# Two graph-attention layers, each with a top-2 expert feed-forward

A Trainium2 kernel in Tile, and a series of changes to it. Each change is traced through the code, then its result is given.

The kernel walks two layers in blocks of 512 rows: `attend` and `route` are generators whose stages the main loop advances with `a(...)` and `r(...)`, one stage per call unless a count is given. Routing picks two experts per row and scatters the normalised rows into per-expert `lists`, and a part's last block pads every list (`fill_up`), plans the remaining slots (`rests`) and restarts `base[l]` at a rounded place. The `Slots` object fetches slots of up to 256 rows, runs the expert matmuls on TensorE and scatters the results, into `res` for layer 0 and as adds into `out` for layer 1. Tile inserts the semaphores; `unordered` removes dependencies inside a named group except those listed in `keep`, so the order in which stages are traced decides which list writes wait for which.

## The inputs

The reference program's inputs, by name, type and shape:

~~~text
x: float32 [128, 64, 256]
adj: int32 [128, 64, 64]
L0_gnn_W: float32 [256, 256]
L0_gnn_a: float32 [512, 1]
L0_ffn_router_w: float32 [8, 256]
L0_ffn_w1: float32 [8, 256, 256]
L0_ffn_b1: float32 [8, 256]
L0_ffn_w2: float32 [8, 256, 256]
L0_ffn_b2: float32 [8, 256]
L1_gnn_W: float32 [256, 256]
L1_gnn_a: float32 [512, 1]
L1_ffn_Wg: float32 [256, 8]
L1_ffn_bg: float32 [8]
L1_ffn_bias: float32 [8]
L1_ffn_W1: float32 [8, 256, 512]
L1_ffn_b1: float32 [8, 512]
L1_ffn_W2: float32 [8, 512, 256]
L1_ffn_b2: float32 [8, 256]
~~~

## The kernel

This version passes the check below.

~~~python
from contextlib import ExitStack, nullcontext
import concourse.bass as bass
import concourse.tile as tile
from concourse import mybir
from concourse.masks import make_identity, make_upper_triangular
from concourse._compat import with_exitstack
F32 = mybir.dt.float32
I32 = mybir.dt.int32
AF = mybir.ActivationFunctionType
ALU = mybir.AluOpType
AX = mybir.AxisListType
SP = mybir.EngineType.SP
ORDERED = {SP, mybir.EngineType.PE, mybir.EngineType.DVE, mybir.EngineType.Activation}
P = 128
NG = 64
D = 256
KD = D // P
E = 8
TT = 4
TB = TT * P
NEG_BIG = 9000000000000000.0
LN_EPS = 1e-5
ALPHA = 0.2
SL = 256
ST = SL // P
ROW = [D + 2, D + 4]
META = D
@with_exitstack
def adj_ffn_kernel(
    ctx: ExitStack,
    tc: tile.TileContext,
    x: bass.AP,
    adj: bass.AP,
    gnn_w: list,
    gnn_a: list,
    router: list,
    w1: list,
    b1: list,
    w2: list,
    b2: list,
    bg: bass.AP,
    gbias: bass.AP,
    out: bass.AP,
):
    nc = tc.nc
    N = x.shape[0]
    NT = N // P
    NB = N // TB
    CUT = NB // 2 + 1
    CAP = N + 2 * SL
    SB = 2 * TB // SL
    FIRST = 3
    LAG = 2
    LATE = 2
    SR = SB * LAG
    SF = SR + E - 1
    KS = (2 * LAG + 2) * SB // 2
    HC = [w.shape[2] // P for w in w1]
    O2 = [KD * h * P for h in HC]
    OB2 = [o + h * D for o, h in zip(O2, HC)]
    OB1 = [o + D for o in OB2]
    WC = [o + h for o, h in zip(OB1, HC)]
    const = ctx.enter_context(tc.tile_pool(name="const", bufs=1))
    work = ctx.enter_context(tc.tile_pool(name="work", bufs=3))
    small = ctx.enter_context(tc.tile_pool(name="small", bufs=2))
    slot = ctx.enter_context(tc.tile_pool(name="slot", bufs=2))
    ps_c = ctx.enter_context(tc.tile_pool(name="ps_c", bufs=2, space=bass.MemoryType.PSUM))
    ps_s = ctx.enter_context(tc.tile_pool(name="ps_s", bufs=1, space=bass.MemoryType.PSUM))
    x_t = x.rearrange("(b t p) d -> b p t d", t=TT, p=P)
    adj_t = adj.rearrange("(b t p) j -> b p t j", t=TT, p=P)
    out_t = out.rearrange("(b t p) d -> b p t d", t=TT, p=P)
    def dram(name, shape):
        return nc.dram_tensor(name, shape, F32, kind="Internal").ap()
    lists = [dram(f"lists{l}", (E * CAP + E * SL, ROW[l])) for l in range(2)]
    bcat = [dram(f"bcat{l}", (E, P, D + HC[l])) for l in range(2)]
    mid = dram("mid", (N, D))
    res = [dram(f"res{i}", (2 * N, D)) for i in range(2)]
    mid_t = mid.rearrange("(b t p) d -> b p t d", t=TT, p=P)
    res_t = [r.rearrange("(b t p k) d -> b p t (k d)", t=TT, p=P, k=2) for r in res]
    sums_t = [mid_t, out_t]
    def part(b):
        return int(b >= CUT)
    ident = const.tile([P, P], F32, name="ident")
    make_identity(nc, ident)
    imod = const.tile([P, NG], F32, name="imod")
    nc.gpsimd.tensor_tensor(imod, ident[:, 0:NG], ident[:, NG : 2 * NG], ALU.add)
    same = const.tile([P, P], F32, name="same")
    nc.gpsimd.memset(same, 0.0)
    for g in range(2):
        r = slice(g * NG, (g + 1) * NG)
        nc.gpsimd.memset(same[r, r], 1.0)
    nhalf = const.tile([P, TT], F32, name="nhalf")
    nc.gpsimd.memset(nhalf, -0.5)
    before = const.tile([P, P], F32, name="before")
    make_upper_triangular(nc, before, 1.0, diag=False)
    ones = const.tile([P, P], F32, name="ones")
    nc.gpsimd.memset(ones, 1.0)
    order = const.tile([P, E], F32, name="order")
    eidx = const.tile([P, 2 * E + 1], F32, name="eidx")
    start = const.tile([P, E], F32, name="start")
    upto = const.tile([P, E, E], F32, name="upto")
    nc.gpsimd.memset(upto, 0.0)
    for e in range(E):
        nc.gpsimd.memset(order[:, e : e + 1], float(E - e))
        nc.gpsimd.memset(start[:, e : e + 1], float(e * CAP))
        nc.gpsimd.memset(upto[:, e, 0 : e + 1], 1.0)
    for e in range(2 * E + 1):
        nc.gpsimd.memset(eidx[:, e : e + 1], float(e))
    pad = const.tile([P, ST, ROW[1]], F32, name="pad")
    nc.gpsimd.memset(pad, 0.0)
    nc.gpsimd.memset(pad[:, :, META : META + 1], float(2 * N))
    nc.gpsimd.memset(pad[:, :, META + 1 : META + 2], -1.0)
    pT_bd = [const.tile([P, TT, P], F32, name=f"pT_bd{i}") for i in range(3)]
    for t in pT_bd:
        nc.gpsimd.memset(t, 0.0)
    gw, av = [], []
    def load_gw(l):
        gw.append(const.tile([P, KD, D + 2], F32, name=f"gw{l}"))
        av.append(const.tile([P, KD, 2], F32, name=f"av{l}"))
        nc.sync.dma_start(
            out=gw[l][:, :, 0:D], in_=gnn_w[l].rearrange("(k p) f -> p k f", p=P)
        )
        nc.sync.dma_start(out=av[l], in_=gnn_a[l])
    def make_gw(l):
        wt = work.tile([P, KD, D], F32, tag="xt", name=f"wt{l}", bufs=2)
        for o in range(KD):
            pt = ps_c.tile([P, D], F32, tag="a", name=f"pwt{l}_{o}")
            for k in range(KD):
                nc.tensor.transpose(
                    pt[:, k * P : (k + 1) * P], gw[l][:, k, o * P : (o + 1) * P], ident
                )
            nc.scalar.copy(wt[:, o, :], pt)
        for k in range(KD):
            pa = ps_c.tile([P, 2], F32, tag="a", name=f"pa{l}_{k}")
            for o in range(KD):
                nc.tensor.matmul(
                    pa,
                    lhsT=wt[:, o, k * P : (k + 1) * P],
                    rhs=av[l][:, o, :],
                    start=(o == 0),
                    stop=(o == KD - 1),
                )
            nc.scalar.copy(gw[l][:, k, D : D + 2], pa)
    rw = [const.tile([P, KD, E], F32, name=f"rw{l}") for l in range(2)]
    gb2 = const.tile([P, 2, E], F32, name="gb2")
    def load_router():
        for l in range(2):
            nc.sync.dma_start(out=rw[l], in_=router[l].rearrange("(k p) e -> p k e", p=P))
        nc.sync.dma_start(out=gb2[:, 0, :], in_=bg.partition_broadcast(P))
        nc.sync.dma_start(out=gb2[:, 1, :], in_=gbias.partition_broadcast(P))
    def counted(name, shape, pattern, base, mult):
        ti = work.tile(shape, I32, tag="ee", name=f"{name}_i")
        nc.gpsimd.iota(ti, pattern=pattern, base=base, channel_multiplier=mult)
        t = const.tile(shape, F32, name=name)
        nc.vector.tensor_copy(t, ti)
        return t
    def gather_biases(l):
        tb = work.tile([P, E, D + HC[l]], F32, tag="yb", name=f"tb{l}", bufs=2)
        nc.sync.dma_start(
            out=tb[:, :, 0:D],
            in_=b2[l].rearrange("e d -> (e d)").partition_broadcast(P).rearrange(
                "p (e d) -> p e d", e=E
            ),
        )
        nc.sync.dma_start(out=tb[:, :, D : D + HC[l]], in_=b1[l])
        if l == 0:
            nc.vector.tensor_scalar(tb[:, :, 0:D], tb[:, :, 0:D], -2.0, None, ALU.add)
        return tb
    def put_biases(l, tb):
        nc.sync.dma_start(out=bcat[l].rearrange("e p d -> p e d"), in_=tb)
    def ln_stats(xb, name):
        st = small.tile([P, TT, 6], F32, tag="st", name=f"st_{name}")
        mv = small.tile([P, TT, 2], F32, tag="mv", name=f"mv_{name}", bufs=4)
        for t in range(TT):
            nc.vector.bn_stats(st[:, t, :], xb[:, t, :])
            nc.vector.bn_aggr(mv[:, t, :], st[:, t, :])
        ve = small.tile([P, TT], F32, tag="ve", name=f"ve_{name}")
        nc.vector.tensor_scalar(ve, mv[:, :, 1], LN_EPS, None, ALU.add)
        rs = small.tile([P, TT], F32, tag="rs", name=f"rs_{name}", bufs=4)
        nc.gpsimd.tensor_tensor(rs, ve, nhalf, ALU.pow)
        return mv, rs
    def ln_apply(xb, stats, outs, name):
        mv, rs = stats
        nb = small.tile([P, TT], F32, tag="nb", name=f"nb_{name}", bufs=4)
        nc.vector.scalar_tensor_tensor(nb, mv[:, :, 0], -1.0, rs, ALU.mult, ALU.mult)
        for t in range(TT):
            nc.scalar.activation(
                outs(t), xb[:, t, :], AF.Identity, bias=nb[:, t : t + 1], scale=rs[:, t : t + 1]
            )
        return nb
    def transposed(src, tag, ptag, name, both):
        xt = work.tile([P, KD, TB], F32, tag=tag, name=f"xt_{name}", bufs=2)
        for k in range(KD):
            pt = ps_c.tile([P, TB], F32, tag=ptag, name=f"pt_{name}_{k}")
            for t in range(TT):
                nc.tensor.transpose(
                    pt[:, t * P : (t + 1) * P], src[:, t, k * P : (k + 1) * P], ident
                )
            if k % 2 == 0 and not both:
                nc.vector.tensor_copy(xt[:, k, :], pt)
            else:
                nc.scalar.copy(xt[:, k, :], pt)
        return xt
    def attend(l, b, blk):
        name = f"g{l}_{b}"
        xs, yb, ai = blk["in"]
        for i in range(2):
            for t in range(TT * l * i // 2, TT * l * (i + 1) // 2):
                for k in range(2):
                    nc.vector.scalar_tensor_tensor(
                        xs[:, t, :],
                        yb[:, t, k * D : (k + 1) * D],
                        cs[:, b * TT + t, k : k + 1],
                        xs[:, t, :],
                        ALU.mult,
                        ALU.add,
                    )
            yield
        stats = ln_stats(xs, name)
        m = work.tile([P, TT, NG], F32, tag="cap", name=f"cap_{name}")
        nc.gpsimd.tensor_scalar(m, ai, 0.0, -NEG_BIG, ALU.is_le, ALU.mult)
        yield
        xn = work.tile([P, TT, D], F32, tag="xn", name=f"xn_{name}", bufs=2)
        ln_apply(xs, stats, lambda t: xn[:, t, :], name)
        yield
        xt = transposed(xn, "xt", "a", name, l == 0 and b < FIRST)
        yield
        wh = work.tile([P, TT, D + 2], F32, tag="wh", name=f"wh_{name}")
        for t in range(TT):
            pw = ps_c.tile([P, D + 2], F32, tag="a", name=f"pw_{name}_{t}")
            for k in range(KD):
                nc.tensor.matmul(
                    pw,
                    lhsT=xt[:, k, t * P : (t + 1) * P],
                    rhs=gw[l][:, k, :],
                    start=(k == 0),
                    stop=(k == KD - 1),
                )
            nc.scalar.copy(wh[:, t, :], pw)
        yield
        sm2 = work.tile([P, TT, NG], F32, tag="sm2", name=f"sm2_{name}")
        nc.vector.tensor_tensor(
            sm2,
            imod.unsqueeze(1).to_broadcast([P, TT, NG]),
            wh[:, :, D + 1 : D + 2].to_broadcast([P, TT, NG]),
            ALU.mult,
        )
        yield
        pe = ps_c.tile([P, TT, NG], F32, tag="a", name=f"pe_{name}")
        nc.tensor.matmul(pe, lhsT=same, rhs=sm2, start=True, stop=False)
        nc.tensor.matmul(
            pe,
            lhsT=ident,
            rhs=wh[:, :, D : D + 1].to_broadcast([P, TT, NG]),
            start=False,
            stop=True,
        )
        ee = work.tile([P, TT, NG], F32, tag="ee", name=f"ee_{name}")
        if l == 1:
            nc.scalar.copy(ee, pe)
            nc.vector.scalar_tensor_tensor(ee, ee, ALPHA, ee, ALU.mult, ALU.max)
            nc.vector.tensor_tensor(ee, ee, m, ALU.add)
        else:
            nc.vector.tensor_tensor(ee, pe, m, ALU.add)
        mx = small.tile([P, TT], F32, tag="emx", name=f"emx_{name}")
        nc.vector.tensor_reduce(mx, ee, AX.X, ALU.max, negate=True)
        sm = small.tile([P, TT], F32, tag="esm", name=f"esm_{name}")
        for t in range(TT):
            nc.scalar.activation(
                ee[:, t, :], ee[:, t, :], AF.Exp, bias=mx[:, t : t + 1],
                accum_out=sm[:, t : t + 1],
            )
        yield
        rc = small.tile([P, TT], F32, tag="erc", name=f"erc_{name}")
        nc.vector.reciprocal(rc, sm)
        nc.vector.tensor_tensor(ee, ee, rc.unsqueeze(2).to_broadcast([P, TT, NG]), ALU.mult)
        yield
        pp = ps_c.tile([NG, TT, P], F32, tag="a", name=f"pp_{name}")
        for t in range(TT):
            nc.tensor.transpose(pp[:, t, :], ee[:, t, :], ident)
        pT = pT_bd[(NB * l + b) % 3]
        nc.vector.tensor_copy(pT[0:NG, :, 0:NG], pp[:, :, 0:NG])
        nc.scalar.copy(pT[NG:P, :, NG:P], pp[:, :, NG:P])
        yield
        po, ex = [], []
        for h in range(TT // 2):
            po.append(ps_c.tile([P, 2, D], F32, tag="a", name=f"po_{name}_{h}"))
            for j in range(2):
                nc.tensor.matmul(
                    po[h][:, j, :],
                    lhsT=pT[:, 2 * h + j, :],
                    rhs=wh[:, 2 * h + j, 0:D],
                    start=True,
                    stop=True,
                )
            ex.append(work.tile([P, 2, D], F32, tag="ex", name=f"ex_{name}_{h}"))
            nc.scalar.activation(ex[h], po[h], AF.Exp)
        yield
        xb = work.tile([P, TT, D], F32, tag="xb", name=f"xb_{name}")
        blk["xb"] = xb
        rs = [slice(2 * h, 2 * h + 2) for h in range(TT // 2)]
        for h, r in enumerate(rs):
            nc.vector.scalar_tensor_tensor(xb[:, r, :], po[h], 0.0, xs[:, r, :], ALU.max, ALU.add)
        yield
        for h, r in enumerate(rs):
            nc.vector.scalar_tensor_tensor(
                xb[:, r, :], ex[h], 1.0, xb[:, r, :], ALU.min, ALU.add
            )
    def largest(lg, name):
        mx = small.tile([P, TT], F32, tag="mx", name=f"mx_{name}", bufs=4)
        nc.vector.tensor_reduce(mx, lg, AX.X, ALU.max)
        eq = small.tile([P, TT, E], F32, tag="eq", name=f"eq_{name}")
        nc.vector.tensor_tensor(
            eq, lg, mx.unsqueeze(2).to_broadcast([P, TT, E]), ALU.is_equal
        )
        nc.vector.tensor_tensor(
            eq, eq, order.unsqueeze(1).to_broadcast([P, TT, E]), ALU.mult
        )
        mo = small.tile([P, TT], F32, tag="mo", name=f"mo_{name}", bufs=4)
        nc.vector.tensor_reduce(mo, eq, AX.X, ALU.max)
        oh = small.tile([P, TT, E], F32, tag="oh", name=f"oh_{name}", bufs=4)
        nc.vector.tensor_tensor(
            oh, eq, mo.unsqueeze(2).to_broadcast([P, TT, E]), ALU.is_equal
        )
        return mx, mo, oh
    cs = const.tile([P, NT, 2], F32, name="cs")
    base = [start, start]
    done = [None, None]
    written = [[], []]
    filled = [[], []]
    summed = []
    def unordered(group, ins, keep=()):
        tc.declare_no_dep(
            ins.ins, group=group, keep=[i.ins for i in keep], reason="different rows"
        )
        tc.add_to_no_dep_group(group, ins.ins)
    def route(l, b, blk):
        name = f"r{l}_{b}"
        xb = blk["xb"]
        stats = ln_stats(xb, name)
        yield
        tn = work.tile([P, TT, ROW[1]], F32, tag="tn", name=f"tn_{name}")
        nb = ln_apply(xb, stats, lambda t: tn[:, t, 0:D], name)
        if l == 0:
            rs1 = small.tile([P, TT], F32, tag="rs1", name=f"rs1_{name}")
            nc.vector.tensor_scalar(rs1, stats[1], 1.0, None, ALU.add)
        yield
        tT = transposed(tn, "tT", "r", name, l == 0 and b < FIRST)
        yield
        pl = ps_c.tile([P, TT, E], F32, tag="r", name=f"pl_{name}")
        for t in range(TT):
            for k in range(KD):
                nc.tensor.matmul(
                    pl[:, t, :],
                    lhsT=tT[:, k, t * P : (t + 1) * P],
                    rhs=rw[l][:, k, :],
                    start=(k == 0),
                    stop=(k == KD - 1),
                )
        lg = small.tile([P, TT, E], F32, tag="lg", name=f"lg_{name}")
        if l == 0:
            nc.vector.tensor_copy(lg, pl)
        else:
            nc.vector.tensor_tensor(lg, pl, gb2[:, 0:1, :].to_broadcast([P, TT, E]), ALU.add)
            nc.vector.tensor_tensor(lg, lg, gb2[:, 1:2, :].to_broadcast([P, TT, E]), ALU.add)
        m1, o1, oh1 = largest(lg, f"{name}a")
        if l == 0:
            for t in range(TT):
                nc.scalar.activation(
                    xb[:, t, :], xb[:, t, :], AF.Identity, bias=nb[:, t : t + 1],
                    scale=rs1[:, t : t + 1],
                )
        ins = nc.scalar.dma_start(out=sums_t[l][b], in_=xb)
        if l == 1:
            unordered("sums", ins)
            summed.append(ins)
        yield
        l2 = small.tile([P, TT, E], F32, tag="l2", name=f"l2_{name}")
        nc.vector.scalar_tensor_tensor(l2, oh1, -1e30, lg, ALU.mult, ALU.add)
        m2, o2, oh2 = largest(l2, f"{name}b")
        mm = small.tile([P, TT, E], F32, tag="mm", name=f"mm_{name}")
        nc.vector.tensor_tensor(mm, oh1, oh2, ALU.add)
        q = small.tile([P, TT], F32, tag="q", name=f"q_{name}")
        nc.vector.tensor_tensor(q, m2, m1, ALU.subtract)
        yield
        nc.scalar.activation(q, q, AF.Exp)
        yield
        r = slice(b * TT, (b + 1) * TT)
        c1 = small.tile([P, TT], F32, tag="c1", name=f"c1_{name}")
        nc.vector.tensor_scalar(c1, q, 1.0, None, ALU.add)
        nc.vector.tensor_scalar(
            tn[:, :, META + 1 : META + 2], o1.unsqueeze(2), -1.0, float(E), ALU.mult, ALU.add
        )
        if l == 0:
            nc.vector.tensor_copy(tn[:, :, META : META + 1], token2[:, r].unsqueeze(2))
            w1st, w2nd, less = cs[:, r, 0:1], cs[:, r, 1:2], 0.0
        else:
            nc.vector.tensor_copy(tn[:, :, META : META + 1], token[:, r].unsqueeze(2))
            w1st, w2nd, less = tn[:, :, META + 2 : META + 3], tn[:, :, META + 3 : META + 4], 1.0
        nc.vector.reciprocal(w1st, c1.unsqueeze(2))
        nc.vector.scalar_tensor_tensor(
            w2nd, q.unsqueeze(2), less, w1st, ALU.subtract, ALU.mult
        )
        yield
        pn = ps_c.tile([P, 2, TT * E], F32, tag="r", name=f"pn_{name}")
        mf = mm.rearrange("p t e -> p (t e)")
        nc.tensor.matmul(pn[:, 0, :], lhsT=before, rhs=mf, start=True, stop=True)
        nc.tensor.matmul(pn[:, 1, :], lhsT=ones, rhs=mf, start=True, stop=True)
        at = small.tile([P, TT + 1, E], F32, tag="at", name=f"at_{name}", bufs=3)
        nc.vector.tensor_copy(at[:, 0, :], base[l])
        for t in range(TT):
            nc.vector.tensor_tensor(
                at[:, t + 1, :], at[:, t, :], pn[:, 1, t * E : (t + 1) * E], ALU.add
            )
        base[l] = at[:, TT, :]
        ps = small.tile([P, TT, E], F32, tag="ps", name=f"ps_{name}")
        nc.vector.tensor_tensor(
            ps, pn[:, 0, :].rearrange("p (t e) -> p t e", e=E), at[:, 0:TT, :], ALU.add
        )
        pos = small.tile([P, 2, TT], F32, tag="pos", name=f"pos_{name}")
        for k, oh in enumerate((oh1, oh2)):
            nc.vector.tensor_tensor(oh, oh, ps, ALU.mult)
            nc.vector.tensor_reduce(pos[:, k, :], oh, AX.X, ALU.add)
        ix = small.tile([P, 2, TT], I32, tag="ix", name=f"ix_{name}")
        nc.vector.tensor_copy(ix, pos)
        yield
        wr = []
        for t in range(TT):
            for k in range(2):
                late = l == 1 and b >= NB - LATE
                if late and len(wr) in (2, 5):
                    yield
                with tc.issue_after(slots.last[-1].ins) if late else nullcontext():
                    ins = nc.gpsimd.indirect_dma_start(
                        out=lists[l],
                        out_offset=bass.IndirectOffsetOnAxis(ap=ix[:, k, t : t + 1], axis=0),
                        in_=tn[:, t, 0 : ROW[l]],
                        in_offset=None,
                    )
                unordered(f"lists{l}", ins, keep=filled[l])
                wr.append(ins)
        written[l].append(wr)
        yield
        if b - (CUT if b >= CUT and l == 0 else 0) >= LAG:
            slots.take(l, b, SB, plan(l, f"p{l}_{b}", SB))
        if b == NB - 1 or (l == 0 and b == CUT - 1):
            bi = small.tile([P, E], I32, tag="bi", name=f"bi{l}_{b}")
            nc.vector.tensor_copy(bi, base[l])
            yield
            for e, at in zip(range(0, E, 2), rests(l, f"p{l}_{b}r")):
                fill_up(l, bi, range(e, e + 2))
                yield
            slots.take(l, b, SF, (*at, sum(written[l], [])), True)
    def fill_up(l, bi, es):
        wr = []
        for e in es:
            r = nc.values_load(
                bi[0:1, e : e + 1], engines=[SP], min_val=0, max_val=E * CAP - SL,
                skip_runtime_bounds_check_because="a list ends within its room",
            )
            ins = nc.sync.dma_start(
                out=lists[l][bass.ds(r, SL), :].rearrange("(t p) d -> p t d", p=P),
                in_=pad[:, :, 0 : ROW[l]],
            )
            unordered(f"lists{l}", ins)
            wr.append(ins)
        written[l].append(wr)
        filled[l].extend(wr)
    def waiting(lf, name):
        gt = small.tile([P, E, KS], F32, tag="gt", name=f"gt_{name}")
        nc.vector.tensor_tensor(
            gt,
            lf.unsqueeze(2).to_broadcast([P, E, KS]),
            steps.unsqueeze(1).to_broadcast([P, E, KS]),
            ALU.is_gt,
        )
        ns = small.tile([P, E], F32, tag="ns", name=f"ns_{name}", bufs=3)
        nc.vector.tensor_reduce(ns, gt, AX.X, ALU.add)
        return ns
    def summed_up(out, ns, name):
        cu = small.tile([P, E, E], F32, tag="cu", name=f"cu_{name}")
        nc.vector.tensor_tensor(cu, upto, ns.unsqueeze(1).to_broadcast([P, E, E]), ALU.mult)
        nc.vector.tensor_reduce(out, cu, AX.X, ALU.add)
    def took(l, ns, name):
        du = small.tile([P, E + 1], F32, tag="du", name=f"du2_{name}", bufs=3)
        nc.vector.tensor_copy(du[:, E : E + 1], done[l][:, E : E + 1])
        nc.vector.tensor_tensor(du[:, 0:E], done[l][:, 0:E], ns, ALU.add)
        done[l] = du
    def plan(l, name, n):
        if done[l] is None:
            du = small.tile([P, E + 1], F32, tag="du", name=f"du_{name}", bufs=3)
            nc.vector.tensor_scalar(du, eidx[:, 0 : E + 1], float(CAP // SL), None, ALU.mult)
            done[l] = du
        lf = small.tile([P, E], F32, tag="lf", name=f"lf_{name}")
        nc.vector.scalar_tensor_tensor(lf, done[l][:, 0:E], -float(SL), base[l], ALU.mult, ALU.add)
        nc.vector.tensor_scalar(lf, lf, float(SL - 1), None, ALU.subtract)
        ns = waiting(lf, name)
        cum = small.tile([P, E], F32, tag="cum", name=f"cum_{name}")
        summed_up(cum, ns, name)
        ge = small.tile([P, n, E], F32, tag="ge", name=f"ge_{name}")
        nc.vector.tensor_tensor(
            ge,
            cum.unsqueeze(1).to_broadcast([P, n, E]),
            snum[:, 0:n].unsqueeze(2).to_broadcast([P, n, E]),
            ALU.is_le,
        )
        es = small.tile([P, SF], F32, tag="es", name=f"es_{name}", bufs=5)
        nc.vector.tensor_reduce(es[:, 0:n], ge, AX.X, ALU.add)
        pv = small.tile([P, E], F32, tag="pv", name=f"pv_{name}")
        nc.vector.tensor_tensor(pv, cum, ns, ALU.subtract)
        w = small.tile([P, E], F32, tag="w", name=f"w_{name}")
        nc.vector.tensor_tensor(w, done[l][:, 0:E], pv, ALU.subtract)
        nc.vector.tensor_tensor(
            ge,
            eidx[:, 0:E].unsqueeze(1).to_broadcast([P, n, E]),
            es[:, 0:n].unsqueeze(2).to_broadcast([P, n, E]),
            ALU.is_equal,
        )
        nc.vector.tensor_tensor(ge, ge, w.unsqueeze(1).to_broadcast([P, n, E]), ALU.mult)
        us = small.tile([P, SF], F32, tag="us", name=f"us_{name}")
        nc.vector.tensor_reduce(us[:, 0:n], ge, AX.X, ALU.add)
        tab = small.tile([P, 2, SF], I32, tag="tab", name=f"tab_{name}", bufs=5)
        nc.vector.tensor_tensor(tab[:, 0, 0:n], us[:, 0:n], snum[:, 0:n], ALU.add)
        nc.vector.tensor_scalar(tab[:, 1, 0:n], es[:, 0:n], float(E - 1), None, ALU.min)
        tk = small.tile([P, E], F32, tag="tk", name=f"tk_{name}")
        nc.vector.tensor_scalar(tk, pv, -1.0, float(n), ALU.mult, ALU.add)
        nc.vector.scalar_tensor_tensor(tk, tk, 0.0, ns, ALU.max, ALU.min)
        took(l, tk, name)
        return es, tab, sum(written[l], [])
    def rests(l, name):
        lf = small.tile([P, E], F32, tag="lf", name=f"lf_{name}")
        nc.vector.scalar_tensor_tensor(lf, done[l][:, 0:E], -float(SL), base[l], ALU.mult, ALU.add)
        ns = waiting(lf, name)
        nc.vector.tensor_scalar(lf, lf, float(P), None, ALU.subtract)
        pairs = waiting(lf, f"{name}p")
        cc = small.tile([P, 2 * E], F32, tag="cc", name=f"cc_{name}", bufs=1)
        nc.vector.tensor_scalar(cc[:, 0:E], pairs, 2.0, None, ALU.mult)
        nc.vector.tensor_tensor(cc[:, E : 2 * E], ns, pairs, ALU.subtract)
        yield
        cum = small.tile([P, 2 * E], F32, tag="cum2", name=f"cum_{name}", bufs=1)
        summed_up(cum[:, 0:E], cc[:, 0:E], f"{name}p")
        summed_up(cum[:, E : 2 * E], cc[:, E : 2 * E], name)
        nc.vector.tensor_scalar(
            cum[:, E : 2 * E], cum[:, E : 2 * E], cum[:, E - 1 : E], None, ALU.add
        )
        np_ = small.tile([P, 1], F32, tag="np", name=f"np_{name}", bufs=1)
        nc.vector.tensor_scalar(np_, cum[:, E - 1 : E], 0.5, None, ALU.mult)
        at = small.tile([P, SF], F32, tag="hat", name=f"hat_{name}", bufs=1)
        nc.vector.scalar_tensor_tensor(at, sful, np_, snum, ALU.min, ALU.add)
        yield
        ge = work.tile([P, SF, 2 * E + 1], F32, tag="ee", name=f"ge_{name}")
        nc.vector.tensor_tensor(
            ge[:, :, 0 : 2 * E],
            cum.unsqueeze(1).to_broadcast([P, SF, 2 * E]),
            at.unsqueeze(2).to_broadcast([P, SF, 2 * E]),
            ALU.is_le,
        )
        vs = small.tile([P, SF], F32, tag="vs", name=f"vs_{name}", bufs=1)
        nc.vector.tensor_reduce(vs, ge[:, :, 0 : 2 * E], AX.X, ALU.add)
        yield
        w = small.tile([P, 2 * E + 1], F32, tag="w2", name=f"w_{name}", bufs=1)
        nc.vector.tensor_tensor(w[:, 0 : 2 * E], cc, cum, ALU.subtract)
        for i in range(2):
            wi = w[:, i * E : (i + 1) * E]
            nc.vector.scalar_tensor_tensor(wi, done[l][:, 0:E], 2.0, wi, ALU.mult, ALU.add)
        nc.vector.tensor_tensor(w[:, E : 2 * E], w[:, E : 2 * E], cc[:, 0:E], ALU.add)
        nc.vector.tensor_scalar(
            w[:, 2 * E : 2 * E + 1], done[l][:, E : E + 1], 2.0, -2.0 * SR, ALU.mult, ALU.add
        )
        nc.vector.tensor_tensor(
            ge,
            eidx.unsqueeze(1).to_broadcast([P, SF, 2 * E + 1]),
            vs.unsqueeze(2).to_broadcast([P, SF, 2 * E + 1]),
            ALU.is_equal,
        )
        nc.vector.tensor_tensor(
            ge, ge, w.unsqueeze(1).to_broadcast([P, SF, 2 * E + 1]), ALU.mult
        )
        us = small.tile([P, SF], F32, tag="us", name=f"us_{name}")
        nc.vector.tensor_reduce(us, ge, AX.X, ALU.add)
        tab = small.tile([P, 2, SF], I32, tag="tab", name=f"tab_{name}", bufs=5)
        nc.vector.tensor_tensor(tab[:, 0, :], us, at, ALU.add)
        es = small.tile([P, SF], F32, tag="es", name=f"es_{name}", bufs=5)
        nc.vector.tensor_scalar(es, vs, float(E), -float(E), ALU.is_ge, ALU.mult)
        nc.vector.tensor_tensor(es, es, vs, ALU.add)
        nc.vector.tensor_scalar(tab[:, 1, :], es, float(E - 1), None, ALU.min)
        took(l, ns, name)
        bu = small.tile([P, E], F32, tag="bu", name=f"bu_{name}")
        nc.vector.tensor_scalar(bu, done[l][:, 0:E], float(SL), None, ALU.mult)
        base[l] = bu
        yield es, tab
    def fetch(sl, name):
        l, rows = sl["l"], P if sl["rest"] else SL
        xg = slot.tile([P, ST, ROW[1]], F32, tag="xg", name=f"xg_{name}", bufs=8)
        for s, r in sl["of"]:
            n = (r.stop - r.start) * P
            u = nc.values_load(
                sl["tab"][0:1, 0, s : s + 1], engines=[SP], min_val=0,
                max_val=(E * CAP + E * SL - n) // rows,
                skip_runtime_bounds_check_because="the plan's places are within the lists",
            )
            ins = nc.sync.dma_start(
                out=xg[:, r, 0 : ROW[l]],
                in_=lists[l][bass.ds(u * rows, n), :].rearrange("(t p) d -> p t d", p=P),
            )
            unordered(f"lists{l}", ins, keep=sl["filled"])
        return xg
    class Slots:
        def __init__(self):
            self.all = []
            self.need = []
            self.nf = self.nw = self.nx = self.nh = self.ny = 0
            self.limit = 0
            self.ready = None
            self.last = []
        def take(self, l, b, n, plan, rest=False):
            es, tab, ins = plan
            slots = [[(s, slice(0, ST))] for s in range(SR if rest else n)]
            if rest:
                for i, s in enumerate(range(SR, n, ST)):
                    of = [(s + t, slice(t, t + 1)) for t in range(min(ST, n - s))]
                    k = (ST + 1) * i + ST if l == 0 else 2 * i + 1 if len(of) > 1 else len(slots)
                    slots.insert(k, of)
            for of in slots:
                self.all.append(
                    {"l": l, "of": of, "es": es, "tab": tab, "filled": ins, "wc": [],
                     "part": part(b), "sums": list(summed), "rest": rest,
                     "st": of[-1][1].stop}
                )
                self.need.extend((len(self.all) - 1, s) for s, _ in of)
        def fetch(self):
            self.limit = self.nf
            while self.nf < min(len(self.all), self.ny + 8):
                sl = self.all[self.nf]
                sl["xg"] = fetch(sl, f"s{self.nf}")
                self.nf += 1
        def weights(self):
            k, s = self.need[self.nw]
            sl = self.all[k]
            l = sl["l"]
            e = nc.values_load(
                sl["tab"][0:1, 1, s : s + 1], engines=[SP], min_val=0, max_val=E - 1,
                skip_runtime_bounds_check_because="the plan's experts are below E",
            )
            wc = slot.tile([P, WC[l]], F32, tag="wc", name=f"wc_s{self.nw}", bufs=4)
            self.nw += 1
            nc.sync.dma_start(
                out=wc[:, 0 : O2[l]].rearrange("p (k f) -> p k f", k=KD),
                in_=w1[l][bass.ds(e, 1), :, :].rearrange("o (k p) f -> p (o k) f", p=P),
            )
            nc.sync.dma_start(
                out=wc[:, O2[l] : OB2[l]].rearrange("p (k f) -> p k f", k=HC[l]),
                in_=w2[l][bass.ds(e, 1), :, :].rearrange("o (k p) f -> p (o k) f", p=P),
            )
            nc.sync.dma_start(
                out=wc[:, OB2[l] : WC[l]],
                in_=bcat[l][bass.ds(e, 1), :, :].rearrange("o p f -> (o p) f"),
            )
            sl["wc"].append(wc)
        def ahead(self):
            used = sum(len(sl["of"]) for sl in self.all[: self.ny])
            while self.nw < min(used + 4, len(self.need)):
                self.weights()
        def x(self):
            k = self.nx
            if k == min(self.limit, self.nf) or k > self.nh + 1:
                return
            self.nx += 1
            sl = self.all[k]
            self.ahead()
            xg = sl["xg"]
            px = ps_s.tile([P, KD, SL], F32, bufs=4, tag="hy", name=f"px_s{k}")
            st, rest, whole = sl["st"], sl["rest"], len(sl["of"]) == 1
            for c in range(KD):
                for t in range(st):
                    nc.tensor.transpose(
                        px[:, c, t * P : (t + 1) * P], xg[:, t, c * P : (c + 1) * P], ident
                    )
            xT = slot.tile([P, KD, SL], F32, tag="xT", name=f"xT_s{k}")
            nc.vector.tensor_copy(xT[:, :, 0 : st * P], px[:, :, 0 : st * P])
            sl["xT"] = xT
            to = slot.tile([P, ST], I32, tag="to", name=f"to_s{k}", bufs=8)
            sl["to"] = to[:, 0:st]
            at, first, s = xg[:, 0:st, META], xg[:, 0:st, META + 1], sl["of"][0][0]
            if whole:
                ne, by = first, sl["es"][:, s : s + 1]
            else:
                ne, by = slot.tile([P, ST], F32, tag="ne", name=f"ne_s{k}"), 0.0
                nc.vector.tensor_tensor(ne, first, sl["es"][:, s : s + ST], ALU.not_equal)
            if sl["l"] == 0:
                nc.vector.scalar_tensor_tensor(sl["to"], ne, by, at, ALU.not_equal, ALU.add)
                return
            if rest:
                sl["place"] = place[:, 0:st] if whole else place[:, 0:1].to_broadcast([P, ST])
                free = slot.tile([P, ST], F32, tag="free", name=f"free_s{k}")
                nc.vector.tensor_tensor(free[:, 0:st], at, sl["place"], ALU.subtract)
                le = slot.tile([P, ST, SL], F32, tag="le", name=f"le_s{k}", bufs=1)
                for _, r in sl["of"]:
                    n = (r.stop - r.start) * P
                    for t in range(r.start, r.stop):
                        nc.vector.tensor_scalar(
                            le[:, t, 0:n], places[:, 0:n], free[:, t : t + 1], None, ALU.is_ge
                        )
                sl["le"] = le
            else:
                nc.vector.tensor_copy(sl["to"], at)
            cf = slot.tile([P, ST], F32, tag="cf", name=f"cf_s{k}", bufs=6)
            sl["cf"] = cf
            nc.vector.scalar_tensor_tensor(
                cf[:, 0:st], ne, by, xg[:, 0:st, META + 3], ALU.not_equal, ALU.mult
            )
            nc.vector.tensor_tensor(cf[:, 0:st], cf[:, 0:st], xg[:, 0:st, META + 2], ALU.add)
        def spare(self, k):
            sl = self.all[k]
            st = sl["st"]
            at = sl["xg"][:, 0:st, META]
            le = sl["le"]
            pu = ps_c.tile([P, ST], F32, tag="r", name=f"pu_s{k}")
            for _, r in sl["of"]:
                for u in range(r.start, r.stop):
                    c = (u - r.start) * P
                    for t in range(r.start, r.stop):
                        nc.tensor.matmul(
                            pu[:, u : u + 1],
                            lhsT=le[:, t, c : c + P],
                            rhs=ones[:, 0:1],
                            start=(t == r.start),
                            stop=(t == r.stop - 1),
                        )
            ix = slot.tile([P, ST], F32, tag="ix", name=f"ix_s{k}")
            ix = ix[:, 0:st]
            nc.vector.scalar_tensor_tensor(ix, sl["place"], -2.0 * N, pu[:, 0:st], ALU.add, ALU.add)
            nc.vector.scalar_tensor_tensor(ix, at, 2.0 * N, ix, ALU.is_equal, ALU.mult)
            nc.vector.tensor_tensor(sl["to"], ix, at, ALU.add)
        def h(self):
            k = self.nh
            self.weighted()
            if k == self.nx or k == self.ny + 2:
                return
            self.nh += 1
            sl = self.all[k]
            l = sl["l"]
            wc, xT = sl["wc"], sl["xT"]
            hT = slot.tile([P, HC[l], SL], F32, tag="hT", name=f"hT_s{k}")
            for f in range(0, HC[l], 2):
                ph = ps_s.tile([P, 2, SL], F32, tag="hy", name=f"ph_s{k}_{f}", bufs=4)
                cols = [slice(r.start * P, r.stop * P) for _, r in sl["of"]]
                for j in range(2):
                    for w, r in zip(wc, cols):
                        for c in range(KD):
                            o = c * HC[l] * P + (f + j) * P
                            nc.tensor.matmul(
                                ph[:, j, r],
                                lhsT=w[:, o : o + P],
                                rhs=xT[:, c, r],
                                start=(c == 0),
                                stop=(c == KD - 1),
                            )
                for j in range(2):
                    for w, r in zip(wc, cols):
                        nc.scalar.activation(
                            hT[:, f + j, r], ph[:, j, r], AF.Gelu if l == 0 else AF.Relu,
                            bias=w[:, OB1[l] + f + j : OB1[l] + f + j + 1],
                        )
            sl["hT"] = hT
            if l == 1 and sl["rest"]:
                self.spare(k)
        def y(self):
            k = self.ny
            self.weighted()
            if k == self.nh:
                return
            self.ny += 1
            sl = self.all[k]
            l = sl["l"]
            wc, hT = sl["wc"], sl["hT"]
            py = ps_s.tile([P, ST, D], F32, tag="hy", name=f"py_s{k}", bufs=4)
            ys = slot.tile([P, ST, D], F32, tag="ys", name=f"ys_s{k}", bufs=4)
            for w, (_, r) in zip(wc, sl["of"]):
                for t in range(r.start, r.stop):
                    for f in range(HC[l]):
                        nc.tensor.matmul(
                            py[:, t, :],
                            lhsT=hT[:, f, t * P : (t + 1) * P],
                            rhs=w[:, O2[l] + f * D : O2[l] + (f + 1) * D],
                            start=(f == 0),
                            stop=(f == HC[l] - 1),
                        )
                nc.vector.tensor_tensor(
                    ys[:, r, :],
                    py[:, r, :],
                    w[:, OB2[l] : OB1[l]].unsqueeze(1).to_broadcast([P, r.stop - r.start, D]),
                    ALU.add,
                )
            sl["ys"] = ys
            for t in range(sl["st"]):
                if l == 0:
                    ins = nc.gpsimd.indirect_dma_start(
                        out=res[sl["part"]],
                        out_offset=self.row(sl, t),
                        in_=ys[:, t, :],
                        in_offset=None,
                        bounds_check=2 * N - 1,
                        oob_is_err=False,
                    )
                    unordered(f"res{sl['part']}", ins)
            if l == 1:
                self.ready = k
            self.ahead()
        def row(self, sl, t):
            return bass.IndirectOffsetOnAxis(ap=sl["to"][:, t : t + 1], axis=0)
        def weighted(self):
            k = self.ready
            if k is None:
                return
            self.ready = None
            sl = self.all[k]
            ys, cf = sl["ys"], sl["cf"]
            now = []
            for t in range(sl["st"]):
                nc.scalar.activation(
                    ys[:, t, :], ys[:, t, :], AF.Identity, scale=cf[:, t : t + 1]
                )
                ins = nc.gpsimd.indirect_dma_start(
                    out=out,
                    out_offset=self.row(sl, t),
                    in_=ys[:, t, :],
                    in_offset=None,
                    compute_op=ALU.add,
                )
                both = now if len(sl["of"]) > 1 else []
                unordered("sums", ins, keep=self.last + sl["sums"] + both)
                now.append(ins)
            self.last = now
    def load_block(l, b, first=None):
        tag, bufs = ("yb", 2) if l == 0 and b == FIRST else ("xs", 3)
        xs = work.tile([P, TT, D], F32, tag=tag, name=f"xs{l}_{b}", bufs=bufs)
        yb = None
        nc.sync.dma_start(out=xs, in_=(mid_t if l else x_t)[b])
        if first:
            first()
        if l:
            yb = work.tile([P, TT, 2 * D], F32, tag="yb", name=f"yb{l}_{b}", bufs=2)
            nc.sync.dma_start(out=yb, in_=res_t[part(b)][b])
        ai = work.tile([P, TT, NG], I32, tag="adj", name=f"adj{l}_{b}")
        nc.sync.dma_start(out=ai, in_=adj_t[b])
        return xs, yb, ai
    def rest_of_lists(l):
        for e in range(E):
            r = E * CAP + e * SL
            nc.sync.dma_start(
                out=lists[l][r : r + SL, :].rearrange("(t p) d -> p t d", p=P),
                in_=pad[:, :, 0 : ROW[l]],
            )
    slots = Slots()
    blks = [{"l": l, "b": b} for l in range(2) for b in range(NB)]
    def there(i):
        return 0 <= i < len(blks) and blks[i]
    def load(i, first=None):
        if there(i):
            k = blks[i]
            if k["l"]:
                assert all(s["l"] or s["part"] != part(k["b"]) for s in slots.all[slots.ny :])
            k["in"] = load_block(k["l"], k["b"], first)
            k["a"] = attend(k["l"], k["b"], k)
    def a(i, n=1):
        if there(i):
            for _ in range(n):
                next(blks[i]["a"], None)
    def r(i, n=1):
        if there(i):
            k = blks[i]
            if "r" not in k:
                k["r"] = route(k["l"], k["b"], k)
            for _ in range(n):
                next(k["r"], None)
    h, y, x = slots.h, slots.y, slots.x
    load(0, lambda: load_gw(0))
    load(1)
    load(2)
    load_router()
    load(FIRST)
    a(0, 3)
    make_gw(0)
    a(0)
    a(1, 3)
    token2 = counted("token2", [P, NT], [[2 * P, NT]], 0, 2)
    token = counted("token", [P, NT], [[P, NT]], 0, 1)
    place = counted("place", [P, ST], [[P, ST]], 0, 1)
    att = lambda b: [(a, b, 2)] + [(a, b)] * 8 + [(a, b, 2), (a, b)]
    chains = [
        (0, att(0)[3:] + [(r, 0)] * 10),
        (1, att(1)[2:] + [(r, 1)] * 10),
        (2, att(2) + [(r, 2)] * 9),
        (8, att(3) + [(r, 3)] * 2),
        (12, [(a, 4, 2), (a, 4), (a, 4)]),
    ]
    turn = 0
    while any(c for _, c in chains):
        for first, chain in chains:
            if turn >= first and chain:
                stage, *what = chain.pop(0)
                stage(*what)
        if turn == 2:
            places = counted("places", [P, SL], [[1, SL]], 0, 0)
            steps = counted("steps", [P, KS], [[SL, KS]], 0, 0)
            snum = counted("snum", [P, SF], [[1, SF]], 0, 0)
            sful = const.tile([P, SF], F32, name="sful")
            nc.vector.tensor_scalar(sful, snum, float(SR), None, ALU.min)
            tb = gather_biases(0)
        if turn == 5:
            put_biases(0, tb)
            load_gw(1)
            tb = gather_biases(1)
            put_biases(1, tb)
        if turn in (6, 8):
            load(4 + (turn - 6) // 2)
        if turn == 11:
            make_gw(1)
            for l in range(2):
                rest_of_lists(l)
        turn += 1
    r(2, 2)
    slots.fetch()
    slots.ahead()
    ctx.enter_context(tc.manual_schedule(engines=ORDERED))
    for t in range(FIRST, len(blks)):
        n = t + 1
        more = slots.nf - slots.ny > SB or len(slots.all) - slots.ny > SB
        if t + 3 != NB:
            load(t + 3)
        a(n)
        h()
        x()
        a(n)
        r(t - 1)
        a(n)
        h()
        r(t)
        slots.fetch()
        if more:
            x()
        a(n)
        r(t)
        early = n < len(blks) and blks[n]["l"] == 1
        if t + 2 != NB:
            a(t + 2)
        if early:
            a(n)
        if not early:
            a(n)
        y()
        r(t - 1)
        if t + 2 != NB:
            a(t + 2)
        (h if more else x)()
        a(n)
        r(t)
        y()
        r(t - 1)
        if t == len(blks) - 1:
            slots.fetch()
        a(t + 2, 1 + 2 * (t + 2 == NB))
        if more:
            x()
        a(n)
        r(t)
        x()
        h()
        r(t - 1)
        a(n)
        if more:
            y()
        x()
        r(t - 1)
        a(n)
        h()
        r(n)
        y()
        a(t + 2)
        r(t - 1)
        r(t)
        r(t)
        y()
        slots.fetch()
        x()
        r(n)
        r(t)
        if t + 3 == NB:
            load(t + 3)
    r(len(blks) - 1)
    h()
    x()
    turn = 0
    while slots.ny < len(slots.all):
        h()
        x()
        y()
        r(len(blks) - 1, 2 if turn == 2 else 1)
        slots.fetch()
        turn += 1
    slots.weighted()
def kernel(**inputs):
    import numpy as _np
    import concourse.bacc as _bacc
    from concourse.bass_utils import run_bass_kernel_spmd as _run
    a = {n: _np.ascontiguousarray(v) for n, v in inputs.items()}
    def laid(v):
        return _np.ascontiguousarray(v)
    def scores(v):
        return laid(v.reshape(2, KD, P).transpose(2, 1, 0))
    def hidden(v):
        return laid(v.reshape(E, -1, P).transpose(2, 0, 1))
    nc = _bacc.Bacc("TRN2", target_bir_lowering=False, num_devices=1)
    arrays = {}
    def given(name, v):
        arrays[f"in_{name}_dram"] = v
        return nc.dram_tensor(
            f"in_{name}_dram", v.shape, mybir.dt.from_np(v.dtype), kind="ExternalInput"
        ).ap()
    n, g, d = a["x"].shape
    args = [
        given("x", a["x"].reshape(n * g, d)),
        given("adj", a["adj"].reshape(n * g, g)),
        [given(f"gnn_w{l}", a[f"L{l}_gnn_W"]) for l in range(2)],
        [given(f"gnn_a{l}", scores(a[f"L{l}_gnn_a"])) for l in range(2)],
        [given("router0", laid(a["L0_ffn_router_w"].T)), given("router1", a["L1_ffn_Wg"])],
        [given("w1_0", a["L0_ffn_w1"]), given("w1_1", a["L1_ffn_W1"])],
        [given("b1_0", hidden(a["L0_ffn_b1"])), given("b1_1", hidden(a["L1_ffn_b1"]))],
        [given("w2_0", a["L0_ffn_w2"]), given("w2_1", a["L1_ffn_W2"])],
        [given("b2_0", a["L0_ffn_b2"]), given("b2_1", a["L1_ffn_b2"])],
        given("bg", a["L1_ffn_bg"]),
        given("bias", a["L1_ffn_bias"]),
    ]
    out = nc.dram_tensor("out_dram", (n * g, d), F32, kind="ExternalOutput").ap()
    with tile.TileContext(nc) as tc:
        adj_ffn_kernel(tc, *args, out)
    r = _run(nc, [arrays], core_ids=[0])
    return r.results[0]["out_dram"].reshape(n, g, d)
~~~

## The check

Each version is built for the chip and then run in the instruction-level simulator with its race detector on. The run must end, and the outputs must be finite and agree with the reference within bounds. A version can fail by a data race (a PSUM bank conflict among them), a semaphore race, a deadlock, NaN or inf, wrong values, a read of memory that it has not written, or a refusal by the build. The simulator fills memory that was never written with NaN and refuses most reads of bytes that still belong to an earlier tile. Tile gives a tile its slot at its first write; tiles of one tag take their slots in the order in which the code first writes them, while other ready work may be reordered; a deadlock over slots is found when the kernel is built.

## Change 1, to the kernel above

~~~diff
--- before.py
+++ after.py
@@ -370,7 +370,7 @@
                     xb[:, t, :], xb[:, t, :], AF.Identity, bias=nb[:, t : t + 1],
                     scale=rs1[:, t : t + 1],
                 )
-        ins = nc.scalar.dma_start(out=sums_t[l][b], in_=xb)
+        ins = nc.gpsimd.dma_start(out=sums_t[l][b], in_=xb)
         if l == 1:
             unordered("sums", ins)
             summed.append(ins)
@@ -421,15 +421,18 @@
         for k, oh in enumerate((oh1, oh2)):
             nc.vector.tensor_tensor(oh, oh, ps, ALU.mult)
             nc.vector.tensor_reduce(pos[:, k, :], oh, AX.X, ALU.add)
+        yield
+        apart = l == 1 or b >= FIRST
+        late = l == 1 and b >= NB - LATE
         ix = small.tile([P, 2, TT], I32, tag="ix", name=f"ix_{name}")
-        nc.vector.tensor_copy(ix, pos)
-        yield
         wr = []
         for t in range(TT):
+            if apart and t:
+                yield
+            if apart or not t:
+                r = slice(t, t + 1 if apart else TT)
+                nc.vector.tensor_copy(ix[:, :, r], pos[:, :, r])
             for k in range(2):
-                late = l == 1 and b >= NB - LATE
-                if late and len(wr) in (2, 5):
-                    yield
                 with tc.issue_after(slots.last[-1].ins) if late else nullcontext():
                     ins = nc.gpsimd.indirect_dma_start(
                         out=lists[l],
@@ -933,6 +936,7 @@
         h()
         x()
         a(n)
+        r(t - 2)
         r(t - 1)
         a(n)
         h()
@@ -958,8 +962,7 @@
         r(t)
         y()
         r(t - 1)
-        if t == len(blks) - 1:
-            slots.fetch()
+        slots.fetch()
         a(t + 2, 1 + 2 * (t + 2 == NB))
         if more:
             x()
@@ -996,7 +999,7 @@
         h()
         x()
         y()
-        r(len(blks) - 1, 2 if turn == 2 else 1)
+        r(len(blks) - 1, 2 if turn in (1, 2) else 1)
         slots.fetch()
         turn += 1
     slots.weighted()
~~~

The change issues the `sums_t` store from gpsimd, splits routing's `ix` conversion and list scatters into per-tile stages, and adjusts the `r` and `slots.fetch` calls. Two things are to be checked: whether `rests` sets `base[l]` to `bu` before the next part's first block copies it into `at`, and whether each `pos` and `ix` slot outlives its block's last scatter.

With `apart` true, `route` copies `base[l]` into `at` in its eighth call, scatters one tile per call in calls 9 to 12, plans in call 13, and pads experts 0-1, 2-3, 4-5 and 6-7 in calls 14 to 17; `base[l] = bu` stands in call 17. A block gets two `r(n)`, seven `r(t)`, six `r(t - 1)` and one `r(t - 2)`. In iteration `CUT`, block `CUT - 1` therefore stops at call 15, while block `CUT` makes calls 8 and 9.

Block `CUT` so scatters tile 0 from the unrounded list ends. In the next iteration `r(t - 2)` makes SP write `pad` over 256 rows from those same ends for experts 4 and 5. That write's `unordered(f"lists{l}", ins)` keeps nothing, and the Trainium skill's DMA page lets only an awaited semaphore order two DMAs: a race.

`pos` and `ix` have two slots each; block b's scatters end in iteration b+1, before block b+2 writes its own. A second fault, calls 17 and 18 never arriving, loses slots only after call 16 has raced.

Verdict: it fails with a data race.

Result: the version failed with a data race.

~~~text
RaceCondition: Single-core race (core 0)
WRITE(lists0) without proper synchronization with prior op WRITE(lists0) that updates DMASW0_49 to 272, but this WRITE only waited on DMASW0_49 >= 256. Both are SDMA packets (numbered per (queue, engine) ring, over the whole run, in the order their producers registered them): prior is packet #128 on SWDGE queue 0 (qPoolDynamic) engine 6; current is packets on HWDGE queue of SP (qSPDynamicHW) engines 0,1,2,3,4,5,6,7,8,9,10,11,12,13,14,15 (#171 on engine 0): different DMA queues, and nothing but a waited semaphore orders packets across queues. Remedy: wait the earlier DMA's semaphore before issu [cut]
[cut]
~~~

## Change 2, to the kernel above

~~~diff
--- before.py
+++ after.py
@@ -80,6 +80,8 @@
     sums_t = [mid_t, out_t]
     def part(b):
         return int(b >= CUT)
+    def last_of_part(i):
+        return i in (CUT - 1, NB - 1, 2 * NB - 1)
     ident = const.tile([P, P], F32, name="ident")
     make_identity(nc, ident)
     imod = const.tile([P, NG], F32, name="imod")
@@ -421,15 +423,18 @@
         for k, oh in enumerate((oh1, oh2)):
             nc.vector.tensor_tensor(oh, oh, ps, ALU.mult)
             nc.vector.tensor_reduce(pos[:, k, :], oh, AX.X, ALU.add)
+        yield
+        apart = l == 1 or b >= FIRST
+        late = l == 1 and b >= NB - LATE
         ix = small.tile([P, 2, TT], I32, tag="ix", name=f"ix_{name}")
-        nc.vector.tensor_copy(ix, pos)
-        yield
         wr = []
         for t in range(TT):
+            if apart and t:
+                yield
+            if apart or not t:
+                r = slice(t, t + 1 if apart else TT)
+                nc.vector.tensor_copy(ix[:, :, r], pos[:, :, r])
             for k in range(2):
-                late = l == 1 and b >= NB - LATE
-                if late and len(wr) in (2, 5):
-                    yield
                 with tc.issue_after(slots.last[-1].ins) if late else nullcontext():
                     ins = nc.gpsimd.indirect_dma_start(
                         out=lists[l],
@@ -443,7 +448,7 @@
         yield
         if b - (CUT if b >= CUT and l == 0 else 0) >= LAG:
             slots.take(l, b, SB, plan(l, f"p{l}_{b}", SB))
-        if b == NB - 1 or (l == 0 and b == CUT - 1):
+        if last_of_part(NB * l + b):
             bi = small.tile([P, E], I32, tag="bi", name=f"bi{l}_{b}")
             nc.vector.tensor_copy(bi, base[l])
             yield
@@ -933,11 +938,13 @@
         h()
         x()
         a(n)
+        r(t - 2)
         r(t - 1)
         a(n)
         h()
+        r(t - 2)
+        r(t - 1)
         r(t)
-        slots.fetch()
         if more:
             x()
         a(n)
@@ -958,8 +965,7 @@
         r(t)
         y()
         r(t - 1)
-        if t == len(blks) - 1:
-            slots.fetch()
+        slots.fetch()
         a(t + 2, 1 + 2 * (t + 2 == NB))
         if more:
             x()
@@ -979,6 +985,7 @@
         y()
         a(t + 2)
         r(t - 1)
+        r(t - 1, int(last_of_part(t - 1)))
         r(t)
         r(t)
         y()
@@ -996,7 +1003,7 @@
         h()
         x()
         y()
-        r(len(blks) - 1, 2 if turn == 2 else 1)
+        r(len(blks) - 1, 2 if turn in (1, 2) else 1)
         slots.fetch()
         turn += 1
     slots.weighted()
~~~

The change splits the `ix` conversion and list scatters into per-tile stages, adds `last_of_part`, and rearranges the `r` and `slots.fetch` calls. Two things are to be checked: whether every scatter counted in the `base[l]` that `plan` reads is already in `written[l]`, and whether a part's last block reaches `base[l] = bu` before the next block copies `base[l]` into `at`.

For `b >= FIRST`, `route` sets `base[l]` in its eighth call, scatters in calls 9 to 12, appends to `written[l]` at the end of call 12 and runs `plan` in call 13. The loop gives two `r(n)`, seven `r(t)`, then in iteration b+1 calls 10 to 16 through `r(t - 1)`; call 13 is the fourth of these, just before `slots.fetch()`. Block b+1 makes its eighth call later in that iteration, at the second `r(t)` of the adjacent pair. So `plan` sees block b's own `base[l]`, whose scatters are all appended. Of blocks 0 to 2 only block 2 reaches `LAG`; it appends in call 9 and plans in `r(2, 2)`, when block 3 has had two calls.

A part's last block pads in calls 14 to 17, and call 17 sets `base[l] = bu`. Its sixteenth call is the late `r(t - 1)`; `r(t - 1, int(last_of_part(t - 1)))` adds the seventeenth, directly above the `r(t)` pair. The next block copies `bu`, and its scatters, traced after every pad, wait through `keep=filled[l]`.

Verdict: it passes the check.

Result: the version passed the check.

## Change 3, on top of change 2

~~~diff
--- before.py
+++ after.py
@@ -372,7 +372,7 @@
                     xb[:, t, :], xb[:, t, :], AF.Identity, bias=nb[:, t : t + 1],
                     scale=rs1[:, t : t + 1],
                 )
-        ins = nc.scalar.dma_start(out=sums_t[l][b], in_=xb)
+        ins = nc.gpsimd.dma_start(out=sums_t[l][b], in_=xb)
         if l == 1:
             unordered("sums", ins)
             summed.append(ins)
@@ -938,7 +938,6 @@
         h()
         x()
         a(n)
-        r(t - 2)
         r(t - 1)
         a(n)
         h()
~~~

The change issues the `sums_t` store from gpsimd instead of scalar and drops the earlier of two `r(t - 2)` calls in the main loop. Two things are to be checked: whether block `t - 2` still takes all its slots before `load` reads its part's `res`, and whether reads of `mid` and scatter-adds into `out` still wait for the store.

A part's last block has 18 stages, and `slots.take(l, b, SF, ...)` is in the last. Two `r(n)`, seven `r(t)`, seven `r(t - 1)` and the `last_of_part` call make 17 by the end of the iteration after its own. The version it starts from made call 18 at the first `r(t - 2)`; the remaining one makes it in the same iteration. Between the two stand `r(t - 1)`, which there only converts and scatters one tile, `a(n)`, and `h()`, which works below `self.nx`. The next `slots.fetch()` finds the same `slots.all`. The takes fall in iterations `CUT + 1` and `NB + 1`; the loads of blocks `NB` and `NB + CUT` fall in iterations `NB - 3` and `NB + CUT - 3`, later for `NB` above 10.

The layer 0 store carries no `unordered`, so `load_block`'s read of `mid_t` waits for it from any queue. The layer 1 store enters `summed` in call 4, list scatters begin in call 9, and `take` copies `list(summed)` afterwards; `weighted` keeps `sl["sums"]`, so each add waits for its rows' stores.

Verdict: it passes the check.

Result: the version passed the check.

## Change 4, to the kernel above

~~~diff
--- before.py
+++ after.py
@@ -370,7 +370,7 @@
                     xb[:, t, :], xb[:, t, :], AF.Identity, bias=nb[:, t : t + 1],
                     scale=rs1[:, t : t + 1],
                 )
-        ins = nc.scalar.dma_start(out=sums_t[l][b], in_=xb)
+        ins = nc.gpsimd.dma_start(out=sums_t[l][b], in_=xb)
         if l == 1:
             unordered("sums", ins)
             summed.append(ins)
@@ -996,7 +996,7 @@
         h()
         x()
         y()
-        r(len(blks) - 1, 2 if turn == 2 else 1)
+        r(len(blks) - 1, 2 if turn in (1, 2) else 1)
         slots.fetch()
         turn += 1
     slots.weighted()
~~~

The change issues the `sums_t` store from gpsimd instead of scalar and advances the last block's routing by two stages on drain turn 1 as well. Two things are to be checked: whether every scatter-add into `out` waits for the store of the rows it touches, and whether the last block's scatters keep a satisfiable order behind `slots.last[-1]`.

In layer 1 the store is traced in `route`'s fourth call and appended to `summed`; the same block's list scatters begin in the ninth. `slots.take` runs after them and stores `list(summed)` as `sl["sums"]`, so every row in a planned slot has its block's store in that list. `weighted` passes `keep=self.last + sl["sums"] + both`, which names the store instruction, not its queue. The Trainium skill's DMA page says a gpsimd DMA raises its semaphore by 16 only once all engines have landed, and the add waits for that.

The last block gets two `r(n)` and seven `r(t)`; call 9 traces scatters 0 and 1. The `r(len(blks) - 1)` after the loop traces three more, and drain turn 0 the last three. The added stage on turn 1 is call 13: `rests` begins and experts 0 and 1 are padded beyond the lists' ends, with no later block to scatter there. Each `issue_after` names `slots.last[-1]`, a scatter-add traced earlier on gpsimd, so every edge runs back and no circle closes.

Verdict: it passes the check.

Result: the version passed the check.

## Change 5, on top of change 3

~~~diff
--- before.py
+++ after.py
@@ -938,6 +938,7 @@
         h()
         x()
         a(n)
+        r(t - 2)
         r(t - 1)
         a(n)
         h()
@@ -984,7 +985,6 @@
         y()
         a(t + 2)
         r(t - 1)
-        r(t - 1, int(last_of_part(t - 1)))
         r(t)
         r(t)
         y()
~~~

The change adds an `r(t - 2)` call early in the main loop and removes the extra `r(t - 1)` stage given to a part's last block. Two things are to be checked: whether `rests` sets `base[l]` to `bu` before the next block's `at` reads it, and whether that last block's final `slots.take` precedes the `load` that reads the part's `res`.

A part's last block scatters in calls 9 to 12, plans in call 13 and pads two experts per call in calls 14 to 17; `base[l] = bu` is in call 17. Two `r(n)`, seven `r(t)` and seven `r(t - 1)` make 16 calls by the end of iteration `CUT` for block `CUT - 1`. In that iteration the `r(t)` pair brings block `CUT` to its eighth call, which copies the unrounded `base[0]`, and the closing `r(t)` scatters its tile 0 from each list's end.

Call 17 comes at the added `r(t - 2)` of iteration `CUT + 1`. SP then writes `pad` for experts 6 and 7 over 256 rows from the same ends. `unordered(f"lists{l}", ins)` keeps no dependency for it, so nothing makes SP wait for the gpsimd scatter: two unordered writes to `lists0`.

Call 18 follows at the second `r(t - 2)`, before the `load` that closes iteration `NB - 3` for `NB` of 10 or more, so the take holds. A second fault, `bu` replacing block `CUT`'s advanced `base[0]`, first reaches block `CUT + 1`, whose scatters come later.

Verdict: it fails with a data race.

Result: the version failed with a data race.

~~~text
RaceCondition: Single-core race (core 0)
WRITE(lists0) without proper synchronization with prior op WRITE(lists0) that updates DMASW2_49 to 272, but this WRITE only waited on DMASW2_49 >= 256. Both are SDMA packets (numbered per (queue, engine) ring, over the whole run, in the order their producers registered them): prior is packet #130 on SWDGE queue 0 (qPoolDynamic) engine 0; current is packets on HWDGE queue of SP (qSPDynamicHW) engines 0,1,2,3,4,5,6,7,8,9,10,11,12,13,14,15 (#176 on engine 0): different DMA queues, and nothing but a waited semaphore orders packets across queues. Remedy: wait the earlier DMA's semaphore before issu [cut]
[cut]
~~~

## Change 6, on top of change 3

~~~diff
--- before.py
+++ after.py
@@ -938,12 +938,12 @@
         h()
         x()
         a(n)
+        r(t - 2)
         r(t - 1)
         a(n)
         h()
-        r(t - 2)
-        r(t - 1)
         r(t)
+        slots.fetch()
         if more:
             x()
         a(n)
~~~

The change moves `r(t - 2)` earlier in the main loop, removes one `r(t - 1)` call, and adds a `slots.fetch` call after the first `r(t)`. Two things are to be checked: whether a part's last block reaches `base[l] = bu` before the next block copies `base[l]` into `at`, and whether each fetched row's scatter is in the slot's `filled` list.

For a part's last block, `base[l] = bu` stands in call 17 of `route`, beside the pads of experts 6 and 7. Two `r(n)`, seven `r(t)`, the six `r(t - 1)` that remain and the `last_of_part` call make 16 by the end of that block's turn in iteration `CUT`. Right below, the `r(t)` pair gives block `CUT` its eighth call, which copies the unrounded `base[0]` into `at`; the closing `r(t)` then scatters its tile 0 from the lists' ends.

In iteration `CUT + 1` the moved `r(t - 2)` runs call 17. SP writes `pad` over 256 rows from those same ends, and `unordered(f"lists{l}", ins)` leaves it no dependency on the gpsimd scatter already traced. The two writes to `lists0` race.

`filled` is `sum(written[l], [])`, taken in call 13 after the append in call 12 and before the next block moves `base[l]`; the added `slots.fetch()` only reads slots already taken, so that place holds. A second fault, call 18 with the final `slots.take` never arriving, costs rows only after call 17 has raced.

Verdict: it fails with a data race.

Result: the version failed with a data race.

~~~text
RaceCondition: Single-core race (core 0)
WRITE(lists0) without proper synchronization with prior op WRITE(lists0) that updates DMASW0_49 to 272, but this WRITE only waited on DMASW0_49 >= 256. Both are SDMA packets (numbered per (queue, engine) ring, over the whole run, in the order their producers registered them): prior is packet #128 on SWDGE queue 0 (qPoolDynamic) engine 0; current is packets on HWDGE queue of SP (qSPDynamicHW) engines 0,1,2,3,4,5,6,7,8,9,10,11,12,13,14,15 (#173 on engine 0): different DMA queues, and nothing but a waited semaphore orders packets across queues. Remedy: wait the earlier DMA's semaphore before issu [cut]
[cut]
~~~

## Change 7, on top of change 2

~~~diff
--- before.py
+++ after.py
@@ -423,18 +423,15 @@
         for k, oh in enumerate((oh1, oh2)):
             nc.vector.tensor_tensor(oh, oh, ps, ALU.mult)
             nc.vector.tensor_reduce(pos[:, k, :], oh, AX.X, ALU.add)
-        yield
-        apart = l == 1 or b >= FIRST
-        late = l == 1 and b >= NB - LATE
         ix = small.tile([P, 2, TT], I32, tag="ix", name=f"ix_{name}")
+        nc.vector.tensor_copy(ix, pos)
+        yield
         wr = []
         for t in range(TT):
-            if apart and t:
-                yield
-            if apart or not t:
-                r = slice(t, t + 1 if apart else TT)
-                nc.vector.tensor_copy(ix[:, :, r], pos[:, :, r])
             for k in range(2):
+                late = l == 1 and b >= NB - LATE
+                if late and len(wr) in (2, 5):
+                    yield
                 with tc.issue_after(slots.last[-1].ins) if late else nullcontext():
                     ins = nc.gpsimd.indirect_dma_start(
                         out=lists[l],
~~~

The change restores the single `ix` conversion and the unsplit list scatters, with yields only for late blocks, while keeping the rearranged main-loop calls. Two things are to be checked: whether `plan` and `rests` read a `base[l]` covering only blocks whose scatters are in `written[l]`, and whether `slots.last` holds an already traced instruction when late scatters call `tc.issue_after`.

With the single conversion, `route` sets `base[l]` in call 8, scatters and appends to `written[l]` in call 9, plans in call 10, and pads in calls 11 to 14, the last setting `base[l] = bu`. After two `r(n)` and seven `r(t)`, iteration b+1 makes calls 10 to 14 through its first five `r(t - 1)`. Block b+1 reaches its own call 8 only at the later `r(t)` pair. So `plan` and `rests` see block b's `base[l]`, its scatters are appended, and the next block copies `bu`. A late block appends in call 11 and plans in call 12, still ahead of that pair.

`slots.last` starts as `[]`; `weighted` replaces it with the traced scatter-adds of a layer 1 slot. The `assert` in `load` at iteration `NB + CUT - 3` requires that no layer 0 slot of that part is left, so later `y()` calls, four unconditional per iteration, work on layer 1 slots and set `ready`. Late scatters first come in iteration `2 * NB - 2`, when `slots.last[-1]` is an earlier gpsimd instruction and the edge runs backwards.

Verdict: it passes the check.

Result: the version passed the check.
